# A change to a kernel

A Trainium2 kernel in raw Bass for eight cores. Each change is traced through the code before it is run; then its result is given, and at the end why.

## The inputs

From the reference program:

~~~python
kernel_name = 'mk_adaln_d2_jaxref_r8_2eeb36'
~~~

The reference program's inputs, by name, type and shape, before any split over the cores:

~~~text
L0_attn_x: float32 [16, 512, 128]
L0_attn_Wq: float32 [128, 512]
L0_attn_Wk: float32 [128, 512]
L0_attn_Wv: float32 [128, 512]
L0_attn_Wout: float32 [512, 128]
L0_attn_bout: float32 [128]
L0_ffn_w_gate: float32 [128, 8]
L0_ffn_w_expert: float32 [128, 128]
L0_ffn_b_expert: float32 [128]
L0_c: float32 [16, 128]
L0_wmod: float32 [128, 768]
L1_attn_Wq: float32 [128, 128]
L1_attn_Wk: float32 [128, 128]
L1_attn_Wv: float32 [128, 128]
L1_attn_bias_table: float32 [255, 16]
L1_attn_ln_gamma: float32 [128]
L1_attn_ln_beta: float32 [128]
L1_ffn_w_router: float32 [128, 8]
L1_ffn_w_gating: float32 [128, 8]
L1_ffn_w_gate: float32 [8, 128, 512]
L1_ffn_w_up: float32 [8, 128, 512]
L1_ffn_w_down: float32 [8, 512, 128]
L1_c: float32 [16, 128]
L1_wmod: float32 [128, 768]
~~~

## The kernel

This version passes the check below. Parts that the changes do not touch are left out, as marked.

~~~python
import numpy as np
import concourse.bass as bass
from concourse import mybir
from concourse.alu_op_type import AluOpType as ALU
from contextlib import ExitStack
F32 = mybir.dt.float32
F32R = mybir.dt.float32r
I32 = mybir.dt.int32
ACT = mybir.ActivationFunctionType
X = mybir.AxisListType.X
CORES = 8
BATCHES, S, D = 16, 512, 128
OWN = BATCHES // CORES
# ... lines 14 to 16 left out
P = 128
NC = S // P
# ... lines 19 to 29 left out
E1, FF = 8, 512
FC = FF // P
TEMP = 0.1
NH = 3
NU = 3
NF = E1 * FC
WARM = 11
LATE1 = ((), (0,), (1, 2), (3,), (4, 5), (6,), (7,), ())
def path_steps(total):
    first, last = total - OWN, total - 1
    steps, mixture = [], []
    def add(k, *s):
        steps.append((k, s))
# ... lines 43 to 65 left out
    def mix():
        if any(s[0] == "gu" for _, s in mixture):
            steps.append(mixture.pop(0))
            if mixture[0][1][0] == "down":
                steps.append(mixture.pop(0))
    for s in (("load",), ("init", 0), ("ln", 0), ("lnb", 0), ("init", 1), ("ht", 0), ("scb",),
              ("proj0", 0), ("v0", 0), ("v0", 1), ("gates",), ("xp",)):
# ... lines 73 to 78 left out
    for k in range(total):
        for p in range(PAIRS):
            maxima, turned = ahead(k, p)
            prev = (k, p - 1) if p else (k - 1, PAIRS - 1)
            for jc in range(NC):
# ... lines 84 to 97 left out
                if jc == 1 and 0 < PAIRS * k + p <= E1:
                    add(k, "expert", PAIRS * k + p - 1)
                if jc in (1, 2):
                    n = len(maxima) // 2
                    steps.extend(maxima[n * (jc - 1):n * jc])
                if jc == 3:
                    steps.append(turned)
# ... lines 105 to 109 left out
                if k < last:
# ... lines 111 to 116 left out
    for n, (k, g) in enumerate(groups):
        prev, nxt = groups[n - 1] if n else None, groups[n + 1] if n + 1 < len(groups) else None
        for jc in range(NC):
            for hp in range(2):
                add(k, "sc1", g, jc, hp)
                if n == jc == hp == 0:
                    add(last, "pv0", PAIRS - 1, NC - 1)
# ... lines 124 to 133 left out
                if n == 2 and not hp:
                    after0(last, (2, jc))
                if hp == 1:
                    if n == 0 and jc == 1:
                        add(last, "z0", PAIRS - 1)
                    if n == 0 and jc > 1:
                        add(last, ("zt", "rz0")[jc - 2], PAIRS - 1)
                    if n == 1:
                        after0(last, (1, jc))
                    if n == 2:
                        before1(last, (2, jc))
# ... lines 145 to 154 left out
                    if n == G + 1 and jc < 3:
                        add(first, *(("lnb", 4), ("ht", 3), ("route",))[jc])
                        if jc == 2:
                            mixture = mixture_steps(first)
                if k == last and g:
                    mix()
        if nxt:
            add(nxt[0], "mt1", nxt[1])
        if n + 2 < len(groups):
            add(groups[n + 2][0], "proj1", groups[n + 2][1])
# ... lines 165 to 180 stand in the diff
SIDE = {"gates", "mt0", "z0", "out0", "count", "full", "pos"}
def on_side(k, s, first):
    return s[0] in SIDE or (s[0] == "ht" and s[1] < 2) or (s[0] in ("mt1", "d1") and k == first)
class Batch:
    def __init__(self, path, k):
        self.path, self.k, self.col = path, k, path.cols[k]
        self.prefix, self.first, self.last = path.prefix(k), k == path.counted, k == len(path.cols) - 1
        self.par = k % 2
class Path:
    def __init__(self, cols):
        self.cols, self.counted, self.last = cols, len(cols) - OWN, len(cols) - 1
        self.steps = path_steps(len(cols))
        self.batches = [Batch(self, k) for k in range(len(cols))]
        self.slot, self.before, last, n = {}, {}, [None] * (NU + 1), 0
        for use in self.steps:
            if use[1][0] in UNITS:
                u = NU if on_side(*use, self.counted) else n % NU
                n += u < NU
                self.slot[use], self.before[use], last[u] = u, last[u], use
        self.last_aside = last[NU]
# ... lines 201 to 204 left out
JOINED = SHORT.steps.index((EARLY + 1, ("sc0", 0, 0)))
assert SHORT.steps[:JOINED] == LONG.steps[:JOINED] and (len(LONG.cols) - len(SHORT.cols)) % 6 % 3 == 0
class Signal:
    def __init__(self, sem, per, early, base=0):
        self.sem, self.per, self.early, self.base = sem, per, early, base
    def at(self, path, batch, n=0):
        assert -self.per <= n < self.per
        if n < 0:
            batch, n = batch - 1, n + self.per
        if batch < 0:
            return self.base
        has = self.early if path.prefix(batch) else self.per
        before = sum(self.early if path.prefix(k) else self.per for k in range(batch))
        return self.base + before + min(n + 1, has)
class Chain:
    def __init__(self, sem):
        self.sem, self.n = sem, 0
    def add(self):
        self.n += 1
        return 1
def build_program(nc, x, cT, wmod, wqkv0, wout0, bout0, wg0, we0, be0, wqk1, wv1T, table, t_last,
                  gamma, beta, wr1, wgu1, wd1, counted, out):
    ctx = ExitStack()
    with ctx:
        def sb(name, shape, dt=F32):
            return ctx.enter_context(nc.sbuf_tensor(name, shape, dt))
        def sem(name):
            return ctx.enter_context(nc.semaphore(name))
# ... lines 233 to 235 left out
        wo = sb("wo", [P, PAIRS, D])
        bo = sb("bo", [P, D])
        wg = sb("wg", [P, E0])
        we = sb("we", [P, D])
        be = sb("be", [P, D])
        w1 = sb("w1", [P, 2, 2, G, 3, QR], F32R)
        wv = sb("wv", [P, D])
        biasd = sb("biasd", [P, H1, 2 * P])
        tlast = sb("tlast", [P, H1])
        wr = sb("wr", [P, 2, E1])
        wgu = sb("wgu", [P, E1, 2, FF])
        wd = sb("wd", [P, E1, FC, D])
        wgate = sb("wgate", [P, 2, 2, D])
# ... lines 249 to 256 left out
        gam = sb("gam", [P, D])
        bet = sb("bet", [P, D])
        xin = sb("xin", [P, NC, D])
        gates = sb("gates", [P, 2, 4, D])
# ... lines 261 to 268 left out
        nrm = sb("nrm", [P, NC, D])
        h32 = sb("h32", [P, S])
        hT = sb("hT", [P, 2, S], F32R)
        xres = sb("xres", [P, 2, NC, D])
# ... lines 273 to 280 left out
        att = sb("att", [P, NC, D])
# ... lines 282 to 284 left out
        sm = sb("sm", [P, NC, 2, E1])
        sm2 = sb("sm2", [P, NC, 2, E1])
        sm3 = sb("sm3", [P, NC, E1])
        sc4 = sb("sc4", [P, 8, NC])
        cs = sb("cs", [P, NC, E0])
        oh = sb("oh", [P, NC, E0])
        ks = sb("ks", [P, S], F32R)
        rz1 = sb("rz1", [P, NC, HG])
        fT = sb("fT", [P, 2, S], F32R)
        cw = sb("cw", [P, 2, NC, E1])
# ... lines 295 to 300 stand in the diff
        X1 = [xs[:, i, :] for i in range(2)]
        K1 = [qk[:, i, :, :, :].rearrange("p a b n -> p (a b) n") for i in range(2)]
        OT = [oT[:, 0:2, :].rearrange("p a n -> p (a n)")[:, 0:S + 2 * P],
              oT[:, 2:4, :].rearrange("p a n -> p (a n)")[:, 0:S + 2 * P]]
        pairs_out = [hs[:, 0, :], hs[:, 1, :], oT[:, 2, :], oT[:, 3, :], oT[:, 0, :], oT[:, 1, :]]
        rz0 = th[:, 0, :]
        rzb = th[:, 1, :]
        zt = acc[:, :, :].rearrange("p c d -> p (c d)")
        scb = hs[:, 2, 0:2 * P].rearrange("p (l m) -> p l m", l=2)
        gbo = hs[:, 2, 2 * P:3 * P]
        gbe = hs[:, 2, 3 * P:4 * P]
        half = att
        vt = PS[:, 0, :].rearrange("p (c d) -> p c d", c=NC)
        gbeta = PS[:, 1, 0:D]
        tv = [PS[:, 1, (1 + i) * D:(2 + i) * D] for i in range(2)]
# ... lines 316 to 319 left out
        raw1 = xres[:, 1, 0:2, :]
# ... lines 321 to 323 left out
        t0 = xres[0:H1, 1, 2, 0:1]
        tabx = nc.dram_tensor("tabx", (H1, 384), F32).ap()
        ring = [ctx.enter_context(nc.psum_tensor(f"ring{u}", [P, 2, S], F32)) for u in range(NU)]
        O = ctx.enter_context(nc.psum_tensor("O", [P, S], F32))
        side = ctx.enter_context(nc.psum_tensor("Y", [P, 1, S], F32))
        ring.append(side)
        Y = side[:, 0, :].rearrange("p (c d) -> p c d", c=NC)
# ... lines 331 to 374 left out
        gu_ps = signal("gu_ps", NF, 0)
        down_ps = signal("down_ps", NF, 0)
# ... lines 377 to 392 left out
        wshi_up = signal("wshi_up", 2 * E1, 0)
        th_up = signal("th_up", NF, 0)
# ... lines 395 to 410 left out
        att_up = signal("att_up", G, 0)
        xf_up = signal("xf_up", 1, 0)
        rt_up = signal("rt_up", 1, 0)
        cw_up = signal("cw_up", 1, 0)
        hs_up = signal("hs_up", NF, 0)
        gs_up = signal("gs_up", NF, 0)
# ... lines 417 to 422 stand in the diff
        dve_a = Chain(sem("vector_a"))
        scb_up = signal("scb_up", 1, 1)
        xp_up = signal("xp_up", 1, 1)
        rstd_up = {n: signal(f"rstd_up{n}", 1, int(n < 2)) for n in range(5)}
        ps0_up = signal("ps0_up", 3 * PAIRS, 3 * PAIRS)
# ... lines 428 to 433 left out
        ws_up = signal("ws_up", 2 * E1, 0)
# ... lines 435 to 437 left out
        def freed_by(s):
            k = s[0]
            if k == "gates":
# ... lines 441 to 483 left out
            return gs_up, s[1]
        def run(eng, parts, chains=()):
            def walk(path, steps):
                for k, step in steps:
                    if step[0] in parts:
                        parts[step[0]](path.batches[k], *step[1:])
            walk(SHORT, SHORT.steps[:JOINED])
            counts = [c.n for c in chains]
            eng.wait_ge(flag_up.sem, flag_up.at(SHORT, EARLY - 1))
            with eng.If(eng.value_load(flag[0:1, 0:1], min_val=0, max_val=1) < 1):
                walk(SHORT, SHORT.steps[JOINED:])
            with eng.Else():
                for c, n in zip(chains, counts):
                    c.n = n
                walk(LONG, LONG.steps[JOINED:])
        def unit(ph, *s):
            return ring[ph.path.slot[ph.k, s]]
        def products(ph, e):
            return O[:, :].rearrange("p (c d) -> p c d", c=NC) if e % 2 and (ph.last or e == E1 - 1) else Y
        def turn(ph, n):
            return (n if ph.first else NF + n) % NH
        def pieces(ph, n):
            if n == NF - 2:
                return [] if ph.last else [(ph.path.batches[ph.k + 1], 0)]
# ... lines 508 to 511 left out
        def normed(ph, n):
            return xin[:, :, :] if n == 0 else att[:, :, :] if n == 3 else xres[:, ph.par, :, :]
        block = ctx.enter_context(nc.Block())
        @block.sync
        def _(sp):
# ... lines 517 to 545 left out
            def expert(ph, e):
                sp.dma_start(wgu[:, e, :, :], wgu1[:, e, :, :]).then_inc(s_ffn, 16)
                sp.dma_start(wd[:, e, :, :], wd1[:, e, :, :]).then_inc(s_ffn, 16)
# ... lines 549 to 554 left out
            def down(ph, n):
                if n == NF - 1:
                    for i in range(2):
                        rows = slice(2 * i, 2 * i + 2)
                        sp.wait_ge(fout_up.sem, fout_up.at(ph.path, ph.k, i))
                        sp.dma_start(ov[ph.col - BEFORE][:, rows, :], acc[:, rows, :]).then_inc(stored.sem, 16)
# ... lines 561 to 563 left out
        def _(pool):
# ... lines 565 to 585 left out
            def scb_step(ph):
# ... lines 587 to 589 left out
                pool.tensor_copy(scb, sT[:, :, ph.col:ph.col + 1].broadcast_to([P, 2, P])).then_inc(scb_up.sem, 1)
            def xp(ph):
# ... lines 592 to 596 left out
                pool.tensor_tensor(gbo, gates[:, ph.par, 0, :], bo[:, :], ALU.mult).then_inc(pool_a.sem, pool_a.add())
                pool.wait_ge(pool_a.sem, pool_a.n)
                pool.tensor_tensor(xres[:, ph.par, :, :], xin[:, :, :], gbo.unsqueeze(1).broadcast_to([P, NC, D]),
                                   ALU.add).then_inc(xp_up.sem, 1)
            def ln(ph, n):
# ... lines 602 to 604 left out
                pool.tensor_tensor(shift[:, :], negmean[:, :], rstd[:, :], ALU.mult).then_inc(rstd_up[n].sem, 1)
# ... lines 606 to 616 left out
            def gate0(ph):
                if ph.first:
                    pool.wait_ge(s_small, 160)
                pool.tensor_tensor(gbe, gates[:, ph.par, 1, :], be[:, :], ALU.mult).then_inc(pool_a.sem, pool_a.add())
                pool.wait_ge(pool_a.sem, pool_a.n)
                pool.wait_ge(y0_up.sem, y0_up.at(ph.path, ph.k))
                pool.tensor_tensor(nrm[:, :, :], nrm[:, :, :], gbe.unsqueeze(1).broadcast_to([P, NC, D]), ALU.add
                                   ).then_inc(yb_up.sem, 1)
            def v1(ph):
                t, last = ph.k, ph.path.last
                if ph.first:
                    pool.wait_ge(pv0_ps.sem, pv0_ps.at(ph.path, last, NC * PAIRS - 1))
                    pool.memset(V1[:, :, :, DH1:DH1 + 1], 1.0).then_inc(s_ones, 1)
                    pool.wait_ge(z0_ps.sem, z0_ps.at(ph.path, last, PAIRS - 1))
# ... lines 631 to 633 left out
                pool.tensor_tensor(vt.rearrange("p c (h m) -> p c h m", h=H1), V1[:, :, :, 0:DH1],
                                   tlast[:, :].unsqueeze(1).unsqueeze(3).broadcast_to([P, NC, H1, DH1]),
                                   ALU.mult).then_inc(vt_up.sem, 1)
            def tv_step(ph):
                t, gate = ph.k, gates[:, ph.par, 2, :]
                pool.tensor_tensor(gbeta, gate, bet[:, :], ALU.mult).then_inc(pool_a.sem, pool_a.add())
                pool.wait_ge(pool_a.sem, pool_a.n)
                pool.tensor_tensor(gate, gate, gam[:, :], ALU.mult).then_inc(g1_up.sem, 1)
                pool.wait_ge(nrm_up[2].sem, nrm_up[2].at(ph.path, t))
                pool.tensor_tensor(xres[:, ph.par, :, :], xres[:, ph.par, :, :],
                                   gbeta.unsqueeze(1).broadcast_to([P, NC, D]), ALU.add
                                   ).then_inc(xb_up.sem, 1)
            def proj1(ph, g):
                t = ph.k
                pool.wait_ge(lo1_up.sem, lo1_up.at(ph.path, t, 2 * g + 1))
                pool.wait_ge(s_rows, 3)
                for h in range(HG):
                    pool.tensor_scalar(K1[g % 2][:, h, :], as32(ks[:, :]), mask[:, h:h + 1], 1.0,
                                       ALU.mult, ALU.mult).then_inc(km_up.sem, 1)
# ... lines 653 to 658 stand in the diff
            pool.wait_ge(s_gconst, 22)
            run(pool, {"scb": scb_step, "xp": xp, "ln": ln,
                    "sum0": sum0, "gate0": gate0, "v1": v1,
                       "tv": tv_step, "proj1": proj1, "post1": post1, "gu": gu},
                [pool_a])
        @block.scalar
        def _(act):
            ID, EXP, TANH, COPY = ACT.Identity, ACT.Exp, ACT.Tanh, ACT.Copy
            act.wait_ge(s_c, 16)
            act.activation(cth, craw, TANH, scale=0.5).then_inc(s_th, 1)
            def init(ph, n):
                if n == 0:
                    act.wait_ge(s_const, 1)
                    act.activation(onesr[:, :], ones[:, :], COPY).then_inc(s_ones0, 1)
                if n == 1:
                    act.wait_ge(s_wq, 16)
                    for q in w0_parts:
                        act.activation(w0[:, 0, q], raw0[:, q], COPY).then_inc(s_whi, 1)
            def ht(ph, l):
                t, u, col = ph.k, unit(ph, "ht", l), ph.col
# ... lines 679 to 682 left out
                if l != 1:
                    to = hT if l < 3 else fTs[1 - ph.first]
                    act.activation(to[:, 0, :], u[:, 0, :], ID, bias=b, scale=c).then_inc(hhi_up[l].sem, 1)
                act.activation(h32[:, :], u[:, 0, :], ID, bias=b, scale=c).then_inc(h32_up[l].sem, 1)
            def lnb(ph, n):
                src = normed(ph, n)
                act.wait_ge(rstd_up[n].sem, rstd_up[n].at(ph.path, ph.k))
                for c in range(NC):
                    i = act.activation(nrm[:, c, :], src[:, c, :], ID, bias=shift[:, c:c + 1], scale=rstd[:, c:c + 1])
# ... lines 692 to 694 left out
            def v0(ph, i):
                act.wait_ge(v0_ps.sem, v0_ps.at(ph.path, ph.k, i))
                act.wait_ge(pv0_ps.sem, pv0_ps.at(ph.path, ph.k, -1))
                act.activation(V[:, 2 * i:2 * i + 2, :], unit(ph, "v0", i)[:, :, :], COPY).then_inc(v0_up.sem, 1)
            def proj0(ph, p):
                act.wait_ge(proj0_ps.sem, proj0_ps.at(ph.path, ph.k, p))
                act.activation(qk[:, p % 2, 0, :, :], unit(ph, "proj0", p)[:, :, :], COPY).then_inc(hi0_up.sem, 1)
            def mt0(ph, p):
                act.wait_ge(mt0_ps.sem, mt0_ps.at(ph.path, ph.k, p))
                act.activation(mrow[:, p % 2, :], unit(ph, "mt0", p)[:, 0, :], COPY).then_inc(m0_up.sem, 1)
            def sc0(ph, p, jc):
# ... lines 706 to 711 left out
                act.activation(Pt[:, jc, :, :], unit(ph, "sc0", p, jc)[:, :, :], EXP,
                               scale=SCALE0).then_inc(p0_up.sem, 1)
            def pv0(ph, p, jc):
# ... lines 715 to 720 left out
                act.activation(pairs_out[q % len(pairs_out)], O[:, :], COPY).then_inc(oc0_up.sem, 1)
            def z0(ph, p):
                act.wait_ge(z0_ps.sem, z0_ps.at(ph.path, ph.k, p))
                act.wait_ge(o0_up.sem, o0_up.at(ph.path, ph.k, p - 1))
                act.activation(rz0, unit(ph, "z0", p)[:, 0, :], COPY).then_inc(zc_up.sem, 1)
            def zt_step(ph, p):
                act.wait_ge(rz_up.sem, rz_up.at(ph.path, ph.k, p))
                act.activation(rzb.rearrange("p (b c) -> p b c", c=QR),
                               rzs[:, :].unsqueeze(2).broadcast_to([P, S // QR, QR]), COPY).then_inc(rzb_up.sem, 1)
# ... lines 730 to 732 left out
            def v1(ph):
                act.wait_ge(v1_ps.sem, v1_ps.at(ph.path, ph.k))
                if ph.first:
                    act.wait_ge(pv0_ps.sem, pv0_ps.at(ph.path, ph.path.last, NC * PAIRS - 1))
# ... lines 737 to 740 left out
                u = unit(ph, "v1")
                act.activation(V1[:, :, :, 0:DH1], u[:, 0, :].rearrange("p (c h m) -> p c h m", c=NC, h=H1),
                               COPY).then_inc(v1_up.sem, 1)
            def tv_step(ph):
                act.wait_ge(tv_ps.sem, tv_ps.at(ph.path, ph.k))
                act.activation(tv[1 - ph.first], unit(ph, "tv")[:, 0, 0:D], COPY).then_inc(tv_up.sem, 1)
            def proj1(ph, g):
                t = ph.k
                act.wait_ge(proj1_ps.sem, proj1_ps.at(ph.path, t, g))
                u = unit(ph, "proj1", g)
                act.activation(X1[g % 2][0:96, :], u[0:96, 0, :], COPY).then_inc(hi1_up.sem, 1)
                act.wait_ge(km_up.sem, km_up.at(ph.path, t, HG * g - 1))
                act.activation(ks[0:96, :], u[0:96, 1, :], COPY).then_inc(hi1_up.sem, 1)
            def mt1(ph, g):
                act.wait_ge(mt1_ps.sem, mt1_ps.at(ph.path, ph.k, g))
                act.activation(X1[g % 2][96:100, :], unit(ph, "mt1", g)[0:4, 0, :], COPY).then_inc(m1_up.sem, 1)
            def sc1(ph, g, jc, hp):
# ... lines 758 to 761 left out
                else:
                    act.wait_ge(pv0_ps.sem, pv0_ps.at(ph.path, ph.path.last, NC * (PAIRS - 1) + n))
                    act.wait_ge(ps0_up.sem, ps0_up.at(ph.path, ph.path.last, 3 * PAIRS - 1))
                act.activation(Pt[:, n % 4, :, :], unit(ph, "sc1", g, jc, hp)[:, :, :], EXP,
                               scale=SCALE1).then_inc(p1_up.sem, 1)
            def d1(ph, g):
# ... lines 768 to 771 left out
                act.activation(OT[g % 2][:, 0:S], O[:, :], COPY).then_inc(ot1_up.sem, 1)
                act.wait_ge(d1_ps.sem, d1_ps.at(ph.path, t, g))
                act.activation(OT[g % 2][:, S:S + 2 * P], unit(ph, "d1", g)[:, 0, 2 * P - 1::-1], COPY).then_inc(ot1_up.sem, 1)
            def weights(ph, m):
                if m == 0:
                    act.wait_ge(s_ffn, 32 * E1)
                hi_parts(ph, m)
            def route(ph):
                act.wait_ge(rt_up.sem, rt_up.at(ph.path, ph.k))
                act.activation(sm2[:, :, 0, :], sm[:, :, 0, :], EXP).then_inc(er_up.sem, 1)
                act.activation(sm2[:, :, 1, :], sm[:, :, 1, :], EXP, scale=1.0 / TEMP).then_inc(er_up.sem, 1)
# ... lines 783 to 788 stand in the diff
                if n >= 2 or not ph.first:
                    act.wait_ge(hs_up.sem, hs_up.at(ph.path, f, n - 2))
                act.activation(th[:, n % 2, :], unit(ph, "gu", n)[:, 0, :], TANH, scale=0.5).then_inc(th_up.sem, 1)
                for b, m in pieces(ph, n):
                    hi_parts(b, m)
            def hi_parts(ph, m):
# ... lines 795 to 799 left out
                act.activation(ws[:, i, 0, :, :], wgu[:, e, :, q * 256:(q + 1) * 256], COPY
                               ).then_inc(wshi_up.sem, 1)
            run(act, {"init": init, "weights": weights, "lnb": lnb, "norm1": norm1, "ht": ht, "v0": v0, "proj0": proj0, "mt0": mt0, "sc0": sc0,
                    "pv0": pv0, "z0": z0, "zt": zt_step, "gate0": gate0, "v1": v1,
                      "tv": tv_step, "proj1": proj1, "mt1": mt1, "sc1": sc1, "d1": d1, "route": route, "gu": gu})
        @block.vector
        def _(dve):
            dve.memset(ones[:, :], 1.0).then_inc(s_const, 1)
            dve.memset(as32(xs[96:128, :, :]), 0.0).then_inc(s_rows, 1)
            def init(ph, n):
                if n == 0:
                    dve.wait_ge(s_th, 1)
                    dve.scalar_tensor_tensor(cth, cth, 1.0, craw, ALU.add, ALU.mult).then_inc(s_silu, 1)
                    dve.wait_ge(s_silu, 1)
                    dve.tensor_scalar(sT[:, :, :], cth, 0.5, None, ALU.mult).then_inc(s_silu, 1)
# ... lines 815 to 825 left out
                if n == 3:
                    dve.wait_ge(s_w1, 16)
                    for k in range(2):
                        r = (raw1[:, k, :].rearrange("p (g m) -> p g m", g=G).unsqueeze(2)
                             .broadcast_to([P, G, 3, QR]))
# ... lines 831 to 840 left out
            def gates_step(ph):
                t, n = ph.k, 1 if ph.prefix else 4
                dve.wait_ge(gates_ps.sem, gates_ps.at(ph.path, t))
                gp = unit(ph, "gates")[:, 0, 0:n * D].rearrange("p (k d) -> p k d", k=n)
                g, hv = gates[:, ph.par, 0:n, :], half[:, 0:n, :]
                dve.tensor_scalar(hv, gp, 0.0, 0.5, ALU.is_ge, ALU.subtract).then_inc(A.sem, A.add())
                dve.wait_ge(A.sem, A.n)
                dve.scalar_tensor_tensor(g, hv, 4.0, gp, ALU.mult, ALU.mult).then_inc(A.sem, A.add())
                dve.wait_ge(A.sem, A.n)
                dve.scalar_tensor_tensor(g, g, 0.5, hv, ALU.max, ALU.mult).then_inc(gates_up.sem, 1)
            def ln(ph, n):
# ... lines 852 to 862 left out
                dve.tensor_scalar(negmean[:, :], mv[:, :, 0], -1.0, None, ALU.mult)
# ... lines 864 to 870 left out
            def proj0(ph, p):
                i = p % 2
                dve.wait_ge(hi0_up.sem, hi0_up.at(ph.path, ph.k, p))
                dve.tensor_tensor(qk[:, i, 1, :, :], unit(ph, "proj0", p)[:, :, :], as32(qk[:, i, 0, :, :]),
                                  ALU.subtract).then_inc(lo0_up.sem, 1)
            def max0(ph, p, k):
                t = ph.k
                dve.wait_ge(max0_ps.sem, max0_ps.at(ph.path, t, 4 * p + k))
                dve.tensor_reduce(nm0[:, k, 0:65:64], unit(ph, "max0", p, k)[:, :, :], X,
# ... lines 880 to 887 left out
            def rz0_step(ph, p):
# ... lines 889 to 893 left out
                dve.tensor_tensor(o, o, rz0, ALU.mult).then_inc(o0_up.sem, 1)
            def wide(g):
                return g.unsqueeze(1).broadcast_to([P, NC, D])
            def out0(ph):
                t, xr = ph.k, xres[:, ph.par, :, :]
# ... lines 899 to 901 left out
                dve.tensor_tensor(nrm[:, :, :], y, wide(gates[:, ph.par, 0, :]), ALU.mult).then_inc(ga0_up.sem, 1)
                dve.wait_ge(ga0_up.sem, ga0_up.at(ph.path, t))
                dve.wait_ge(xp_up.sem, xp_up.at(ph.path, t))
                dve.tensor_tensor(xr, xr, nrm[:, :, :], ALU.add).then_inc(A.sem, A.add())
# ... lines 906 to 908 left out
            def gate0(ph):
# ... lines 910 to 920 left out
                dve.tensor_tensor(nrm[:, :, :], y, wide(gates[:, ph.par, 1, :]), ALU.mult).then_inc(y0_up.sem, 1)
# ... lines 922 to 925 left out
            def choose(lg, t):
# ... lines 927 to 930 left out
                dve.scalar_tensor_tensor(sm3[:, :, :], sm[:, :, 0, :], 0.0,
                                         rev[:, :].unsqueeze(1).broadcast_to([P, NC, E0]),
                                         ALU.is_equal, ALU.mult).then_inc(A.sem, A.add())
# ... lines 934 to 938 left out
            def count(ph):
# ... lines 940 to 947 left out
                dve.scalar_tensor_tensor(cs[:, 0, :], cs[:, 1, :], valid[:, ph.col:ph.col + 1], cs[:, 0, :],
                                         ALU.mult, ALU.add).then_inc(counts_up.sem, 1)
            def full(ph):
                dve.wait_ge(full_ps.sem, full_ps.at(ph.path, ph.k))
                dve.tensor_reduce(sc4[:, 0, 0:1], unit(ph, "full")[:, 0, 0:E0], X, ALU.min).then_inc(A.sem, A.add())
                dve.wait_ge(A.sem, A.n)
                dve.scalar_tensor_tensor(flag[:, :], sc4[:, 0, 0:1], float(CAP), valid[:, EARLY:EARLY + 1],
                                         ALU.is_lt, ALU.mult).then_inc(flag_up.sem, 1)
            def pos(ph):
                t, xr = ph.k, xres[:, ph.par, :, :]
                dve.wait_ge(pos_ps.sem, pos_ps.at(ph.path, t))
                ps = unit(ph, "pos")[:, 0, 0:NC * E0].rearrange("p (c e) -> p c e", c=NC)
                dve.scalar_tensor_tensor(sm3[:, :, :], ps, float(CAP), oh[:, :, :], ALU.is_le, ALU.mult
# ... lines 961 to 965 left out
                dve.tensor_tensor(sc4[:, 5, :], sc4[:, 4, :], sc4[:, 3, :], ALU.mult).then_inc(A.sem, A.add())
                dve.wait_ge(A.sem, A.n)
                dve.wait_ge(yb_up.sem, yb_up.at(ph.path, t))
                for c in range(NC):
                    i = dve.scalar_tensor_tensor(xr[:, c, :], nrm[:, c, :], sc4[:, 5, c:c + 1], xr[:, c, :],
                                                 ALU.mult, ALU.add)
                i.then_inc(A.sem, A.add())
                dve.wait_ge(A.sem, A.n)
            def proj1(ph, g):
                t = ph.k
                u = unit(ph, "proj1", g)
# ... lines 977 to 982 left out
            def max1(ph, g, k):
# ... lines 984 to 986 left out
                dve.tensor_reduce(nm1[:, g % 2, 2 * half:2 * half + 2, h], unit(ph, "max1", g, k)[:, :, :], X,
                                  ALU.max, negate=True).then_inc(max1_up.sem, 1)
            def nat(ph, g):
                t = ph.k
                dve.wait_ge(nat_ps.sem, nat_ps.at(ph.path, t, g))
                u = unit(ph, "nat", g)
# ... lines 993 to 997 left out
                dve.tensor_tensor(a, o[:, :, :, 0:DH1],
                                  rz1[:, :, :].unsqueeze(3).broadcast_to([P, NC, HG, DH1]), ALU.mult).then_inc(A.sem, A.add())
                dve.wait_ge(A.sem, A.n)
                dve.tensor_tensor(a[:, 0:2], a[:, 0:2], d[:, :, :, 0:DH1], ALU.add).then_inc(att_up.sem, 1)
            def post1(ph):
                dve.wait_ge(tv_up.sem, tv_up.at(ph.path, ph.k))
                dve.wait_ge(att_up.sem, att_up.at(ph.path, ph.k, G - 1))
                dve.tensor_tensor(att[:, :, :], att[:, :, :], wide(tv[1 - ph.first]), ALU.add).then_inc(A.sem, A.add())
                dve.wait_ge(A.sem, A.n)
                ln(ph, 3)
            def gain1(ph):
                t, xr = ph.k, xres[:, ph.par, :, :]
                dve.wait_ge(nrm_up[3].sem, nrm_up[3].at(ph.path, t))
                dve.wait_ge(g1_up.sem, g1_up.at(ph.path, t))
                dve.tensor_tensor(nrm[:, :, :], nrm[:, :, :], wide(gates[:, ph.par, 2, :]), ALU.mult
# ... lines 1013 to 1015 left out
                dve.tensor_tensor(xr, nrm[:, :, :], xr, ALU.add).then_inc(xf_up.sem, 1)
                dve.wait_ge(xf_up.sem, xf_up.at(ph.path, t))
            def route(ph):
                t = ph.k
                dve.wait_ge(route_ps.sem, route_ps.at(ph.path, t))
                lg = unit(ph, "route")[:, 0, 0:NC * 2 * E1].rearrange("p (c k e) -> p (c k) e", c=NC, k=2)
# ... lines 1022 to 1024 left out
                dve.tensor_tensor(d, lg, sc4[:, 0:2, :].rearrange("p a c -> p (a c)").unsqueeze(2)
                                  .broadcast_to([P, 2 * NC, E1]), ALU.subtract).then_inc(rt_up.sem, 1)
# ... lines 1027 to 1029 left out
                dve.tensor_tensor(sm3[:, :, :], sm2[:, :, 0, :], sm2[:, :, 1, :], ALU.mult).then_inc(A.sem, A.add())
# ... lines 1031 to 1034 left out
                dve.tensor_tensor(sc4[:, 4, :], s2v[:, :, 0], s2v[:, :, 1], ALU.mult).then_inc(A.sem, A.add())
                dve.wait_ge(A.sem, A.n)
                dve.tensor_tensor(sm3[:, :, :], sm3[:, :, :], w8(sc4[:, 4, :]), ALU.mult).then_inc(A.sem, A.add())
# ... lines 1038 to 1044 left out
                dve.tensor_tensor(cw[:, ph.par, :, :], sm3[:, :, :], w8(sc4[:, 6, :]), ALU.mult).then_inc(cw_up.sem, 1)
            def lo_parts(ph, m):
                f = ph.k
                e, q, i = m // 4, (m // 2) % 2, (m // 2) % 2
                dve.wait_ge(wshi_up.sem, wshi_up.at(ph.path, f, m // 2))
                dve.tensor_tensor(ws[:, i, 1, :, :], wgu[:, e, :, q * 256:(q + 1) * 256],
                                   as32(ws[:, i, 0, :, :]), ALU.subtract).then_inc(ws_up.sem, 1)
            def gu(ph, n):
                f = ph.k
# ... lines 1054 to 1067 stand in the diff
                    for c in range(NC):
                        i = dve.tensor_scalar(acc[:, c, :], ys[:, c, :], w[:, c, e:e + 1], None, ALU.mult)
# ... lines 1070 to 1081 stand in the diff
                    dve.wait_ge(A.sem, A.n)
                    dve.tensor_tensor(acc[:, :, :], acc[:, :, :], xr, ALU.add).then_inc(A.sem, A.add())
                    return
                for c in range(NC):
                    i = dve.scalar_tensor_tensor(vt[:, c, :], ys[:, c, :], w[:, c, e:e + 1], gates[:, ph.par, 3, :],
                                                 ALU.mult, ALU.mult)
                    if c % 2:
                        half_out, done = slice(c - 1, c + 1), (last_up if c < NC - 1 else acc_up)
# ... lines 1090 to 1092 left out
                        dve.tensor_tensor(acc[:, half_out, :], acc[:, half_out, :], vt[:, half_out, :], ALU.add
                                          ).then_inc(fout_up.sem, 1)
            run(dve, {"init": init, "gates": gates_step, "ln": ln, "gain1": gain1, "ht": ht, "proj0": proj0,
                    "max0": max0, "zt": zt_step, "rz0": rz0_step,
                      "out0": out0, "gate0": gate0, "count": count, "full": full, "pos": pos, "proj1": proj1,
                      "max1": max1, "nat": nat, "weights": lo_parts, "post1": post1, "route": route, "gu": gu, "down": down}, [dve_a])
        @block.tensor
        def _(pe):
            def mm(o, lhsT, rhs, start=True, stop=True, **k):
                return pe.matmul(o, lhsT, rhs, start=start, stop=stop, **k)
            pe.wait_ge(s_const, 1)
            for _ in range(WARM):
                mm(O[:, 0:P], ones[:, :], ones[:, :])
# ... lines 1106 to 1108 left out
            for k in range(8):
                i = mm(mp[:, k, :], rawm[:, k, :], sT[:, k // 4, :])
# ... lines 1111 to 1121 left out
            def split3(o, w_hi, w_lo, m_hi, m_lo):
                mm(o, w_hi, m_hi, stop=False)
                mm(o, w_lo, m_hi, start=False, stop=False)
                return mm(o, w_hi, m_lo, start=False)
            def gates_step(ph):
                u = claim(ph, "gates")
# ... lines 1128 to 1130 left out
                if ph.prefix:
                    i = mm(u[:, 0, 0:D], scb[:, 0, :], wgate[:, 0, 0, :])
                else:
                    for l in range(2):
                        i = mm(u[:, 0, 256 * l:256 * l + 256], scb[:, l, :],
# ... lines 1136 to 1155 left out
            def proj0(ph, p):
# ... lines 1157 to 1162 left out
                for k in range(2):
                    mm(u[:, k, :], w0[:, 0, cols[k]], hT[:, 0, :], stop=False)
                    mm(u[:, k, :], w0[:, 1, cols[k]], hT[:, 0, :], start=False, stop=False)
                pe.wait_ge(hlo_up[0].sem, hlo_up[0].at(ph.path, t))
                for k in range(2):
                    i = mm(u[:, k, :], w0[:, 0, cols[k]], hT[:, 1, :], start=False)
# ... lines 1169 to 1217 left out
            def out0(ph):
# ... lines 1219 to 1222 left out
                for p in range(PAIRS):
                    o = pairs_out[(PAIRS * t + p) % len(pairs_out)]
                    pe.wait_ge(o0_up.sem, o0_up.at(ph.path, t, p))
                    for c in range(NC):
                        i = mm(u[:, 0, c * P:(c + 1) * P], o[:, c * P:(c + 1) * P], wo[:, p, :],
                               start=p == 0 and c == 0, stop=p == PAIRS - 1 and c == NC - 1,
                               skip_group_check=True)
# ... lines 1230 to 1246 left out
            def full(ph):
                u = claim(ph, "full")
                pe.wait_ge(counts_up.sem, counts_up.at(ph.path, ph.k))
                mm(u[:, 0, 0:E0], ones[:, :], cs[:, 0, :]).then_inc(full_ps.sem, 1)
# ... lines 1251 to 1257 left out
            def v1(ph):
                u = claim(ph, "v1")
                pe.wait_ge(h32_up[2].sem, h32_up[2].at(ph.path, ph.k))
                for c in range(NC):
                    i = mm(u[:, 0, c * P:(c + 1) * P], h32[:, c * P:(c + 1) * P], wv[:, :])
                i.then_inc(v1_ps.sem, 1)
            def tv_step(ph):
                u = claim(ph, "tv")
                pe.wait_ge(vt_up.sem, vt_up.at(ph.path, ph.k))
                for c in range(NC):
                    i = mm(u[:, 0, 0:D], ones[:, :], vt[:, c, :], start=c == 0, stop=c == NC - 1)
# ... lines 1269 to 1280 left out
            def max1(ph, g, k):
# ... lines 1282 to 1286 left out
                for j in range(2):
                    c = 2 * half + j
                    i = mm(u[:, j, :], X1[b][0:96, c * P:(c + 1) * P], K1[b][0:96, h, :])
# ... lines 1290 to 1296 left out
            def sc1(ph, g, jc, hp):
# ... lines 1298 to 1300 left out
                for i2 in range(2):
                    i = mm(u[:, i2, :], K1[b][:, 2 * hp + i2, jc * P:(jc + 1) * P], X1[b][:, :])
                i.then_inc(sc1_ps.sem, 1)
            def pv1(ph, g, jc):
# ... lines 1305 to 1311 left out
                elif jc == 0:
                    pe.wait_ge(oc0_up.sem, oc0_up.at(ph.path, ph.path.last, PAIRS - 1))
                for h in range(HG):
                    i = mm(O[QR * h:QR * h + QR, :], V1[:, jc, HG * g + h, :], Pt[:, (n + h // 2) % 4, h % 2, :],
                           start=jc == 0, stop=jc == NC - 1)
                i.then_inc(pv1_ps.sem, 1)
            def d1(ph, g):
# ... lines 1319 to 1322 left out
                for h in range(HG):
                    hh = HG * g + h
                    r = slice(QR * h, QR * h + QR)
                    mm(u[r, 0, 0:2 * P], V1[:, 3, hh, :], biasd[:, hh, :], stop=False)
                    i = mm(u[r, 0, P:2 * P], V1[:, 2, hh, :], biasd[:, hh, 0:P], start=False)
# ... lines 1328 to 1336 left out
            def route(ph):
                u = claim(ph, "route")
                pe.wait_ge(h32_up[3].sem, h32_up[3].at(ph.path, ph.k))
                for c in range(NC):
                    i = mm(u[:, 0, 16 * c:16 * c + 16], h32[:, c * P:(c + 1) * P],
                           wr[:, :, :].rearrange("p k e -> p (k e)"))
                i.then_inc(route_ps.sem, 1)
            def gu(ph, n):
                f = ph.k
                u, to = claim(ph, "gu", n), fTs[1 - ph.first]
                if n == 0:
                    pe.wait_ge(hlo_up[3].sem, hlo_up[3].at(ph.path, f))
                i2, c0 = (n // 2) % 2, 128 * (n % 2)
                pe.wait_ge(ws_up.sem, ws_up.at(ph.path, f, n // 2))
                for k in range(2):
                    i = split3(u[:, k, :], ws[:, i2, 0, k, c0:c0 + P], ws[:, i2, 1, k, c0:c0 + P],
                               to[:, 0, :], to[:, 1, :])
# ... lines 1354 to 1360 stand in the diff
                    pe.wait_ge(sig.sem, sig.at(ph.path, k, m))
# ... lines 1362 to 1371 stand in the diff
                     "pos": pos, "v1": v1, "tv": tv_step, "proj1": proj1, "max1": max1, "mt1": mt1, "sc1": sc1, "pv1": pv1,
                     "d1": d1, "nat": nat, "route": route, "gu": gu, "down": down})
def kernel(L0_attn_x, L0_attn_Wq, L0_attn_Wk, L0_attn_Wv, L0_attn_Wout, L0_attn_bout, L0_ffn_w_gate,
           L0_ffn_w_expert, L0_ffn_b_expert, L0_c, L0_wmod, L1_attn_Wq, L1_attn_Wk, L1_attn_Wv,
           L1_attn_bias_table, L1_attn_ln_gamma, L1_attn_ln_beta, L1_ffn_w_router, L1_ffn_w_gating,
           L1_ffn_w_gate, L1_ffn_w_up, L1_ffn_w_down, L1_c, L1_wmod):
# ... lines 1378 to 1381 left out
    wmod = np.stack([np.asarray(L0_wmod).reshape(D, 6, D), np.asarray(L1_wmod).reshape(D, 6, D)], axis=1)
# ... lines 1383 to 1385 left out
    shared = {
# ... lines 1387 to 1401 left out
        "wd1": a(np.asarray(L1_ffn_w_down).reshape(E1, FC, P, D).transpose(2, 0, 1, 3)),
    }
    inputs = []
    for core in range(CORES):
# ... lines 1406 to 1412 left out
    out = nc.dram_tensor("out", (OWN, S, D), F32, kind="ExternalOutput").ap()
# ... lines 1414 to 1416 left out
~~~

## The check

Each version is built for the chip and then run in the instruction-level simulator with its race detector on. The run must end, and the outputs must be finite and agree with the reference within bounds. A version can fail by a data race, a semaphore race, a deadlock, NaN or inf, wrong values, a read of memory that it has not written, or a refusal by the build. The simulator fills memory that was never written with NaN and refuses most reads of bytes that still belong to an earlier tile.

## Change 1, to the kernel above

~~~diff
--- before.py
+++ after.py
@@ -165,16 +165,19 @@
     for s in (("pv1", G - 1, NC - 1), ("d1", G - 1), ("nat", G - 1), ("post1",), ("norm1",), ("gain1",), ("ln", 4), ("lnb", 4), ("ht", 3), ("route",)):
         add(last, *s)
         mix()
-    rest, then = mixture[-2:], mixture_steps(last)
+    rest, then = mixture[-2:], mixture_steps(last, True)
     steps += mixture[:-2] + [then[0], rest[0], then[1], rest[1]] + then[2:]
     return steps
-def mixture_steps(k):
+def mixture_steps(k, ends=False):
     steps = []
     for n in range(NF + 2):
         if n < NF:
             steps.append((k, ("gu", n)))
         if n >= 2:
             steps.append((k, ("down", n - 2)))
+    if ends:
+        i = steps.index((k, ("gu", NF - 1)))
+        steps[i - 1:i + 1] = steps[i], steps[i - 1]
     return steps
 UNITS = {"gates", "ht", "v0", "proj0", "max0", "mt0", "sc0", "z0", "out0", "gate0", "pos", "v1", "tv",
          "proj1", "max1", "mt1", "sc1", "d1", "nat", "route", "gu", "count", "full"}
@@ -295,6 +298,7 @@
         hs = sb("hs", [P, NH, S])
         th = sb("th", [P, 2, S])
         acc = sb("acc", [P, NC, D])
+        wdg = sb("wdg", [P, 2, FC, D])
         ws = (w0[:, :, :].rearrange("p a n -> p (a n)")[:, 0:4 * FF]
               .rearrange("p (a b k m) -> p a b k m", a=2, b=2, k=2))
         V1 = V[:, :, :].rearrange("p c (h m) -> p c h m", h=H1)
@@ -417,6 +421,11 @@
         acc_up = signal("acc_up", E1, 0)
         fout_up = signal("fout_up", 2, 0)
         last_up = signal("last_up", 1, 0)
+        half_ps = sem("half_of_last_product")
+        s_lasths = sem("last_hidden_units")
+        s_copied = sem("last_up_units_copied")
+        s_fold = sem("gate_in_last_experts")
+        s_gated = sem("others_gated")
         full_ps = signal("full_ps", 1, 0, 1)
         flag_up = signal("flag_up", 1, 0, 1)
         counts_up = signal("counts_up", 1, 1)
@@ -653,6 +662,8 @@
             def post1(ph):
                 ln(ph, 3)
             def gu(ph, n):
+                if ph.last and n == NF - 1:
+                    return
                 pool.wait_ge(gs_up.sem, gs_up.at(ph.path, ph.k, n))
                 pool.tensor_tensor(hs[:, turn(ph, n), :], hs[:, turn(ph, n), :], th[:, n % 2, :], ALU.mult
                                    ).then_inc(hs_up.sem, 1)
@@ -783,6 +794,13 @@
             def gu(ph, n):
                 f = ph.k
                 act.wait_ge(gu_ps.sem, gu_ps.at(ph.path, f, n))
+                if ph.last and n == NF - 1:
+                    act.wait_ge(hs_up.sem, hs_up.at(ph.path, f, n - 2))
+                    act.activation(th[:, n % 2, :], unit(ph, "gu", n)[:, 0, :], TANH, scale=0.5).then_inc(th_up.sem, 1)
+                    act.wait_ge(down_ps.sem, down_ps.at(ph.path, f, n - NH))
+                    act.activation(hs[:, turn(ph, n), :], unit(ph, "gu", n)[:, 1, :], COPY, scale=0.5
+                                   ).then_inc(s_copied, 1)
+                    return
                 if n >= NH or not ph.first:
                     act.wait_ge(down_ps.sem, down_ps.at(ph.path, f, n - NH))
                 act.activation(hs[:, turn(ph, n), :], unit(ph, "gu", n)[:, 1, :], COPY, scale=0.5)
@@ -1054,14 +1072,45 @@
                 dve.wait_ge(th_up.sem, th_up.at(ph.path, f, n))
                 dve.scalar_tensor_tensor(th[:, n % 2, :], th[:, n % 2, :], 1.0, unit(ph, "gu", n)[:, 0, :],
                                          ALU.add, ALU.mult).then_inc(gs_up.sem, 1)
+                if ph.last and n == NF - 1:
+                    dve.wait_ge(gs_up.sem, gs_up.at(ph.path, f, n))
+                    dve.wait_ge(s_copied, 1)
+                    dve.tensor_tensor(hs[:, turn(ph, n), :], hs[:, turn(ph, n), :], th[:, n % 2, :], ALU.mult
+                                      ).then_inc(s_lasths, 1)
                 for b, m in pieces(ph, n):
                     lo_parts(b, m)
+            def gate_last(ph, n):
+                xr, gate = xres[:, ph.par, :, :], gates[:, ph.par, 3, :]
+                for i in range(2):
+                    if n == 5 + 4 * i:
+                        dve.tensor_tensor(wdg[:, i, :, :], wd[:, E1 - 2 + i, :, :],
+                                          gate.unsqueeze(1).broadcast_to([P, FC, D]), ALU.mult).then_inc(s_fold, 1)
+                if n == FC * (E1 - 2) + 1:
+                    dve.wait_ge(acc_up.sem, acc_up.at(ph.path, ph.k, E1 - 3))
+                    dve.tensor_tensor(acc[:, :, :], acc[:, :, :], wide(gate), ALU.mult).then_inc(A.sem, A.add())
+                    dve.wait_ge(A.sem, A.n)
+                    dve.tensor_tensor(acc[:, :, :], acc[:, :, :], xr, ALU.add).then_inc(s_gated, 1)
             def down(ph, n):
                 f, e = ph.k, n // FC
+                if ph.last:
+                    gate_last(ph, n)
                 if n % FC != FC - 1:
                     return
+                xr, ys, w = xres[:, ph.par, :, :], products(ph, e), cw[:, ph.par, :, :]
+                if ph.last and e == E1 - 1:
+                    dve.wait_ge(acc_up.sem, acc_up.at(ph.path, f, e - 1))
+                    for c in range(NC):
+                        if c == 0:
+                            dve.wait_ge(half_ps, 1)
+                        if c == 2:
+                            dve.wait_ge(down_ps.sem, down_ps.at(ph.path, f, n))
+                        half_ys = ys if c < 2 else Y
+                        i = dve.scalar_tensor_tensor(acc[:, c, :], half_ys[:, c, :], w[:, c, e:e + 1], acc[:, c, :],
+                                                     ALU.mult, ALU.add)
+                        if c % 2:
+                            i.then_inc(fout_up.sem, 1)
+                    return
                 dve.wait_ge(down_ps.sem, down_ps.at(ph.path, f, n))
-                xr, ys, w = xres[:, ph.par, :, :], products(ph, e), cw[:, ph.par, :, :]
                 if e == 0:
                     dve.wait_ge(cw_up.sem, cw_up.at(ph.path, f))
                     dve.wait_ge(stored.sem, stored.at(ph.path, f, -1))
@@ -1070,12 +1119,14 @@
                     i.then_inc(acc_up.sem, 1)
                     return
                 dve.wait_ge(acc_up.sem, acc_up.at(ph.path, f, e - 1))
+                if ph.last and e == E1 - 2:
+                    dve.wait_ge(s_gated, 1)
                 if e < E1 - 1:
                     for c in range(NC):
                         i = dve.scalar_tensor_tensor(acc[:, c, :], ys[:, c, :], w[:, c, e:e + 1], acc[:, c, :],
                                                      ALU.mult, ALU.add)
                     i.then_inc(acc_up.sem, 1)
-                    if e < E1 - 2:
+                    if ph.last or e < E1 - 2:
                         return
                     dve.wait_ge(acc_up.sem, acc_up.at(ph.path, f, e))
                     dve.tensor_tensor(acc[:, :, :], acc[:, :, :], wide(gates[:, ph.par, 3, :]), ALU.mult).then_inc(A.sem, A.add())
@@ -1354,7 +1405,10 @@
                 i.then_inc(gu_ps.sem, 1)
             def down(ph, n):
                 f, e, fc = ph.k, n // FC, n % FC
-                pe.wait_ge(hs_up.sem, hs_up.at(ph.path, f, n))
+                if ph.last and n == NF - 1:
+                    pe.wait_ge(s_lasths, 1)
+                else:
+                    pe.wait_ge(hs_up.sem, hs_up.at(ph.path, f, n))
                 if n == 0 and ph.first:
                     k, prev = ph.path.last_aside
                     sig, m = freed_by(prev)
@@ -1362,10 +1416,19 @@
                 if fc == 0 and ph.first and e == E1 - 1:
                     pe.wait_ge(ot1_up.sem, ot1_up.at(ph.path, ph.path.last, 2 * G - 2))
                 elif fc == 0:
-                    pe.wait_ge(acc_up.sem, acc_up.at(ph.path, f, e - 2 if ph.last else e - 1))
+                    pe.wait_ge(acc_up.sem, acc_up.at(ph.path, f, e - 2 if ph.last and e < E1 - 1 else e - 1))
+                w = wd[:, e, fc, :]
+                if ph.last and e >= E1 - 2:
+                    pe.wait_ge(s_fold, e - E1 + 3)
+                    w = wdg[:, e - E1 + 2, fc, :]
                 for c in range(NC):
-                    i = mm(products(ph, e)[:, c, :], hs[:, turn(ph, n), c * P:(c + 1) * P], wd[:, e, fc, :],
-                           start=fc == 0 and c == 0, stop=fc == FC - 1 and c == NC - 1, skip_group_check=True)
+                    two = ph.last and e == E1 - 1 and c >= 2
+                    i = mm((Y if two else products(ph, e))[:, c, :], hs[:, turn(ph, n), c * P:(c + 1) * P], w,
+                           start=fc == 0 and c in ((0, 2) if two else (0,)),
+                           stop=fc == FC - 1 and (c == NC - 1 or ph.last and e == E1 - 1 and c == 1),
+                           skip_group_check=True)
+                    if ph.last and n == NF - 1 and c == 1:
+                        i.then_inc(half_ps, 1)
                 i.then_inc(down_ps.sem, 1)
             run(pe, {"gates": gates_step, "ht": ht, "v0": v0, "proj0": proj0, "max0": max0, "mt0": mt0,
                      "sc0": sc0, "pv0": pv0, "z0": z0, "out0": out0, "gate0": gate0, "count": count, "full": full,
~~~

### Trace

1. The hunks, in order.
- `path_steps`/`mixture_steps`: with `ends`, swaps ("gu", 31) with the step before it, for the last batch only.
- SBUF: new `wdg` [128, 2, 4, 128] F32, 4096 bytes per partition.
- Five new plain semaphores: `half_ps`, `s_lasths`, `s_copied`, `s_fold`, `s_gated`.
- Pool `gu`: skips n = 31 of the last batch.
- ACT `gu`: for that n, TANH first, then COPY into `hs`, then return.
- DVE `gu`: for that n, multiplies `hs` by `th` itself.
- DVE `gate_last`: folds the gate into `wdg`, gates `acc` and adds `xr`.
- DVE `down`: new last-expert branch reading O for c < 2 and Y for c >= 2; new wait on `s_gated`; early return for e = 6.
- PE `down`: new waits, `wdg` as rhs, last product split over banks O and Y, `half_ps` at c = 1.

2. Step order. `mixture_steps` emits at n = 30 gu30, down28; at n = 31 gu31, down29; then down30, down31. `i` points at gu31 and `i - 1` at down28, so the tail is gu30, gu31, down28, down29, down30, down31. The splice uses only `then[0]` and `then[1]`, which remain gu0 and gu1. `down` is not in UNITS, so ring slots and `before` are unchanged. The SHORT/LONG prefix assertion concerns steps before JOINED, which do not change.

3. Does the swap deadlock PE? The PE queue runs gu29, down27, gu30, gu31, down28. Claiming for gu31 needs the slot of gu28 free, by `return gs_up, s[1]`, so `gs_up` for 28. DVE's gu28 needs ACT's gu28, whose COPY waits for `down_ps` 25, already behind on PE. `ws_up` for pair 15 was also needed by gu30, which precedes. PE reaches down28.

4. down28 on PE: e = 7, fc = 0. It waits `acc_up` at e - 1 = 6, since `e < E1 - 1` is false. DVE gives that in down27, which precedes gu30 and gu31 on DVE. It waits `s_fold` >= 7 - 8 + 3 = 2, given at DVE's n = 9. It waits `hs_up` 28, from Pool, which needs `gs_up` 28. No waited item lies behind DVE's gu31.

5. The gu31 chain. ACT waits `gu_ps` 31 and `hs_up` 29, runs TANH into `th[:, 1]`, waits `down_ps` 28, and copies into `hs` slot (32 + 31) % 3 = 0. down28 read slot (32 + 28) % 3 = 0, so that wait is the right one. DVE waits `th_up`, writes `th`, increments `gs_up`, waits on it, waits `s_copied` 1, multiplies, and increments `s_lasths`. PE down31 waits `s_lasths` 1. The links are ACT -> DVE -> PE; no cycle, since ACT's wait is for down28, and no item that down28 waits for lies behind DVE's gu31.

6. Races in that chain. Pool's read of `th[:, 1]` for n = 29 is covered by `hs_up` 29. Pool's older write of slot 0 (n = 28) reaches ACT through `hs_up` 28, PE and `down_ps` 28. DVE reads unit bank 0 while ACT may read unit bank 1; the Trainium skill's PSUM page makes a collision a matter of one bank and quadrant, and `[:, 0, :]` and `[:, 1, :]` of [P, 2, 512] F32 are separate 2 KiB banks. ACT's TANH on bank 0 ends before `th_up`. No later unit claims this slot, so the reversed ACT order does not endanger the `gs_up` release.

7. Skipped increments. `hs_up` ends one short in the last batch. Its printed waiters are ACT at n - 2 <= 29 and PE, now excluded for 31. `acc_up` for e = 7 and `last_up` are no longer given; the store waits on `fout_up` only. ACT returns before `pieces`, while DVE still runs it: could `lo_parts` wait for an absent `hi_parts`? The body for n = 31 is partly left out. A piece of the current batch would have to precede gu31's own need of `ws_up` 15, and there is no next batch, so the printed code leaves nothing to issue there.

8. `gate_last`. n = 5 writes `wdg[:, 0]` from `wd[:, 6]`; n = 9 writes `wdg[:, 1]` from `wd[:, 7]`. Is `wd` loaded, as DVE sees it? ACT waits `s_ffn` 32 * 8 = 256, all sixteen DMAs, then gives `wshi_up`, which DVE waited on in `lo_parts`. The gate row 3 was written by DVE's `gates_step` early in the batch, with many own-semaphore waits since; `tv_step` rewrites only row 2. Operands are all SBUF F32 over partitions 0 to 127. The fold runs before `if n % FC != FC - 1: return`, so n = 5, 9 and 25 are reached.

9. Gating of `acc`. At n = 25 DVE waits `acc_up` e = 5 (given at n = 23), multiplies, waits A, adds `xr`, gives `s_gated`. At n = 27 the e = 6 branch waits `s_gated` 1, then adds w6 * (hs @ (wd6 * gate)). At e = 7 the same with w7. The total is xr + gate * (sum of w_e y_e) over all eight experts: experts 0 to 5 gated once in `acc`, 6 and 7 gated once in the weights. PE uses `wdg` index e - 6 = 0 and 1, matching. The e = 6 early return drops the old gate and residual, so neither is applied twice. The first batch keeps the old route.

10. Banks in the last product. Even e uses Y, odd e uses O. At e = 7, c = 0, 1 go to O and c = 2, 3 to Y. Y's readers at e = 6 finished by `acc_up` 6; O's at e = 5 earlier. Start flags at fc = 0: c = 0 (O) and c = 2 (Y) clear their banks; c = 1 and 3 find clear bits and overwrite. For fc = 1 to 3 nothing starts, so each column adds. Each bank gets one clear per group, as the PSUM page requires.

11. Reading the halves. `half_ps` rides on c = 1 of n = 31. Matmuls complete in program order by the Trainium skill's TensorE page, so c = 0 is done too. DVE then reads O while PE writes Y, different banks. c = 2 waits `down_ps` 31. Each DVE instruction has one PSUM tensor, one SBUF tensor and a [P, 1] scalar. `fout_up` gets two increments, at c = 1 and 3, its `per` of 2; SP stores rows 0:2 and 2:4 after each, disjoint from the rows still being written.

12. Double emission. Both If and Else contain these steps, but only one branch executes, so each plain semaphore gets its count once. `s_fold` has one incrementing engine and monotone thresholds. The SBUF total cannot be formed from the printed allocations; growth is 4 KiB.

13. Weighing. No fault emerges. The riskiest new access is the DVE product into `hs` slot 0, last read by down28; it is closed by `act.wait_ge(down_ps.sem, down_ps.at(ph.path, f, n - NH))` followed by `s_copied`. Residual risk is the unseen SBUF total and the hidden lines. The forecast is that the version passes.

Verdict before the run: it passes the check (chance of passing: 89 in 100).

### Result

The version passed the check. It also gave the right result on a Trainium2 chip.

## Why change 1 passed

A near version failed with a data race:

~~~text
PsumBankConflict: PSUM bank conflict (core 0): DVE READ(O) and the earlier PE WRITE(O) both use PSUM bank 6, partitions 0-31, and nothing orders them: the earlier instruction is PE instruction #2414 and engine DVE is only synchronized with PE instructions through #2412.
Prior Instruction I-13712 :  PE Matmult out=[dt.float32@O_set+384:[[512, 128], [1, 128]]] in=[dt.float32@wdg_set+896:[[1024, 128], [1, 128]], dt.float32@hs_set+384:[[1536, 128], [1, 128]]] start_tensor_calc=False stop_tensor_calc=True tile_size=(128, 128) tile_position=(0, 0)  update:S[down_ps]++1
[cut]
~~~

From that version to this one:

~~~diff
--- before.py
+++ after.py
@@ -1105,5 +1105,6 @@
                         if c == 2:
                             dve.wait_ge(down_ps.sem, down_ps.at(ph.path, f, n))
-                        i = dve.scalar_tensor_tensor(acc[:, c, :], ys[:, c, :], w[:, c, e:e + 1], acc[:, c, :],
+                        half_ys = ys if c < 2 else Y
+                        i = dve.scalar_tensor_tensor(acc[:, c, :], half_ys[:, c, :], w[:, c, e:e + 1], acc[:, c, :],
                                                      ALU.mult, ALU.add)
                         if c % 2:
@@ -1416,5 +1417,5 @@
                     pe.wait_ge(ot1_up.sem, ot1_up.at(ph.path, ph.path.last, 2 * G - 2))
                 elif fc == 0:
-                    pe.wait_ge(acc_up.sem, acc_up.at(ph.path, f, e - 2 if ph.last else e - 1))
+                    pe.wait_ge(acc_up.sem, acc_up.at(ph.path, f, e - 2 if ph.last and e < E1 - 1 else e - 1))
                 w = wd[:, e, fc, :]
                 if ph.last and e >= E1 - 2:
@@ -1422,6 +1423,9 @@
                     w = wdg[:, e - E1 + 2, fc, :]
                 for c in range(NC):
-                    i = mm(products(ph, e)[:, c, :], hs[:, turn(ph, n), c * P:(c + 1) * P], w,
-                           start=fc == 0 and c == 0, stop=fc == FC - 1 and c == NC - 1, skip_group_check=True)
+                    two = ph.last and e == E1 - 1 and c >= 2
+                    i = mm((Y if two else products(ph, e))[:, c, :], hs[:, turn(ph, n), c * P:(c + 1) * P], w,
+                           start=fc == 0 and c in ((0, 2) if two else (0,)),
+                           stop=fc == FC - 1 and (c == NC - 1 or ph.last and e == E1 - 1 and c == 1),
+                           skip_group_check=True)
                     if ph.last and n == NF - 1 and c == 1:
                         i.then_inc(half_ps, 1)
~~~

The last expert is read in two halves while PE is still finishing it, so the split of banks is the tight place. In the passing version `two = ph.last and e == E1 - 1 and c >= 2` sends c = 2 and 3 to `Y`, and `half_ys = ys if c < 2 else Y` reads them there.

After `half_ps`, DVE reads only O for c = 0 and 1, while PE's remaining products write Y. The rule comes from the message and the PSUM page: two engines in one bank and quadrant conflict even at different columns.

The near version kept all four products in O. Its message names I-13712, PE #2414, writing `O_set+384` (c = 3) from `wdg_set+896` (expert 7, fc 3) and `hs_set+384`, with `update:S[down_ps]++1`: the final product of n = 31. DVE was ordered only through #2412, the c = 1 product that gives `half_ps`. The DVE read is likely the c = 0 accumulation; the message does not name it.

Using Y needs two more things. PE must wait for `acc_up` of expert 6, Y's last reader, hence `and e < E1 - 1`. Y also needs its own clear at c = 2, hence `c in ((0, 2) if two else (0,))`. Versions lacking only one of these were not run.

The trace in hindsight. The forecast was right. Steps 10 and 11 decided it: separate banks, a start in each, and `acc_up` 6 before Y is reused. Recounted: slot (32 + 31) % 3 = 0, confirmed by `hs_set+384` in the message; `s_fold` thresholds 1 and 2; 8 * 2 * 16 = 256 for `s_ffn`; gating at n = 25. Step 7 rested partly on the left-out body of `pieces`, and step 12 left the SBUF total open; the pass settles both. Step 13 ranked the `hs` slot 0 product as riskiest, whereas the near run shows the early half read of O was where a close variant broke.

To carry over. When a change lets DVE read part of a PSUM result before PE finishes the rest, check that the remaining matmuls write another bank. Then check that this bank's last reader is awaited and that its group has its own start.
